# A change to a kernel

A Trainium2 kernel in Tile for eight cores. Each change is traced through the code before it is run; then its result is given, and at the end why.

## The kernel

This version passes the check below. Lines that stand in the diff are not repeated here, as marked.

~~~python
import concourse.bass as bass
import concourse.tile as tile
from concourse import mybir
from concourse.masks import make_identity
F32 = mybir.dt.float32
BF = mybir.dt.bfloat16
AF = mybir.ActivationFunctionType
OP = mybir.AluOpType
CORES = ("core_a", "core_b", "hbm")
EPS = 1e-5
SHIFT = 20.0
SCALE = 1.0 / (32.0 ** 0.5)
ROWS = [
    ("L0_xattn_ln1_s", 4), ("L0_xattn_ln1_b", 4), ("L0_xattn_b_qkv", 12),
    ("L0_xattn_ln2_s", 4), ("L0_xattn_ln2_b", 4), ("L0_xattn_b_q", 4), ("L0_xattn_b_kv", 8),
    ("L0_xattn_ln3_s", 4), ("L0_xattn_ln3_b", 4), ("L0_xattn_b1", 16),
    ("L1_xattn_theta_b", 1), ("L1_xattn_w_b", 2), ("L1_xattn_bn_gamma", 2),
    ("L1_xattn_bn_beta", 2), ("L1_xattn_bn_mean", 2), ("L1_xattn_bn_var", 2),
]
def input_shard_spec():
    return {
        "x": (CORES, None, None),
        "ctx_2048": (CORES, None, None),
        "mask_Bx1xSxS2_ff1": (CORES, None, None, None),
    }
def kernel(tc, ins, outs):
    nc = tc.nc
    out = outs[0]
    g = {k.replace("L0_xattn_", "").replace("L1_xattn_", "l1_"): v for k, v in ins.items()}
    with tc.sbuf_pool(name="const", bufs=1) as C, tc.sbuf_pool(name="big", bufs=1) as BIG, tc.sbuf_pool(name="work", bufs=2) as W, \
            tc.psum_pool(name="ps_sc", bufs=2) as PSC, tc.psum_pool(name="ps_cx", bufs=1) as PCX, tc.psum_pool(name="ps_dn", bufs=1) as PDN, \
# ... lines 32 to 137 stand in the diff
            ps = pj(BF, 1024)
            for kt in range(2):
                for qt in range(2):
# ... lines 141 to 147 stand in the diff
        q2T = C.tile([128, 4, 512], BF, name="q2T")
        k2T = C.tile([128, 4, 512], BF, name="k2T")
        v2 = C.tile([128, 4, 512], BF, name="v2")
        def projT(dst, m, w, c0, src, t0, n, bias, eng):
            ps = pj()
            for k in range(4):
                nc.tensor.matmul(ps[:, 0:n], lhsT=w[:, k, c0:c0 + 128], rhs=src[:, k, t0:t0 + n],
                                 start=(k == 0), stop=(k == 3))
            if eng == "act":
                nc.scalar.activation(dst[:, m, t0:t0 + n], ps[:, 0:n], AF.Identity, bias=bias)
            else:
                nc.vector.tensor_scalar(dst[:, m, t0:t0 + n], ps[:, 0:n], bias, None, op0=OP.add)
        def projN(dst, tt, w, c0, src, eng):
            ps = pj()
            for k in range(4):
                nc.tensor.matmul(ps[:], lhsT=src[:, k, tt * 128:(tt + 1) * 128], rhs=w[:, k, c0:c0 + 512],
                                 start=(k == 0), stop=(k == 3))
            if eng == "act":
# ... lines 166 to 176 stand in the diff
        onehot = C.tile([128, 4, 32], BF, name="onehot")
        nc.vector.memset(onehot[:], 0.0)
        nc.vector.memset(onehot[:, 0, :], 1.0)
        nc.vector.memset(onehot[:, 0, 1:4], 0.0)
        for j in range(1, 4):
            nc.vector.memset(onehot[:, j, j:j + 1], 1.0)
        sel = C.tile([128, 4, 128], BF, name="sel")
        for j in range(4):
# ... lines 185 to 247 stand in the diff
            nc.vector.tensor_tensor(out_bc[:], ps[:], bc[bname][:], op=OP.add)
        ctxT = C.tile([128, 4, 512], BF, name="ctxT")
        ctx2T = C.tile([128, 4, 512], BF, name="ctx2T")
        bao = C.tile([128, 512], BF, name="bao")
        bco = C.tile([128, 512], BF, name="bco")
        x1 = C.tile([128, 4, 512], BF, name="x1")
# ... lines 254 to 297 stand in the diff
            for f in range(16):
                ps = pj()
                for k in range(4):
# ... lines 301 to 306 stand in the diff
                for f in range(16):
                    nc.tensor.matmul(ps[:], lhsT=hT[:, f, tt * 128:(tt + 1) * 128], rhs=w2[:, f, :],
                                     start=(f == 0), stop=(f == 15))
                nc.vector.tensor_tensor(x1[:, tt, :], ps[:], x1[:, tt, :], op=OP.add)
        pgT = C.tile([128, 2, 256], BF, name="pgT")
        wwT = C.tile([128, 256], BF, name="wwT")
        bns = C.tile([128, 2], F32, name="bns")
        cst = C.tile([128, 2], F32, name="cst")
        thb = C.tile([128, 1], BF, name="thb")
        AT = C.tile([128, 2, 2, 256], BF, name="AT")
        ob = C.tile([128, 2, 2], F32, name="ob")
        def l1_weights():
            ps = pj(BF, 1024)
            for ct in range(2):
                for w in range(2):
# ... lines 322 to 337 stand in the diff
                nc.vector.tensor_scalar(wws[:, t, :], ww[:, t, :], bns[:, t:t + 1], None, op0=OP.mult)
            ps = pj(BF, 1024)
            for t in range(2):
# ... lines 341 to 348 stand in the diff
                    for ct in range(2):
                        nc.tensor.matmul(ps[:, mm * 256:(mm + 1) * 256],
                                         lhsT=c_sb[:, 2 * b + ct, m * 128:(m + 1) * 128], rhs=pgT[:, ct, :],
# ... lines 352 to 376 stand in the diff
            for t in range(2):
                ps = pj()
                for ct in range(2):
                    nc.tensor.matmul(ps[:], lhsT=AT[:, b, ct, t * 128:(t + 1) * 128], rhs=x1[:, 2 * b + ct, :],
                                     start=(ct == 0), stop=(ct == 1))
                nc.vector.scalar_tensor_tensor(y[:, t, :], ps[:], ob[:, b, t:t + 1], x1[:, 2 * b + t, :],
                                               op0=OP.add, op1=OP.add)
            with tc.collective(replica_groups=[list(range(8))], shared_outs=[every[b][:]], sems=1) as cc:
                (recv,) = cc.sems
                cc.remote_dma_broadcast_einops(every[b][:].rearrange("p r t n -> p r (t n)"),
                                               y[:].rearrange("p t n -> p (t n)"),
                                               remote_sem=recv, repeat="R p f -> S p R f")
                cc.wait_inc(recv, 16, acquire=[every[b][:]])
            ov = out.rearrange("(r b) (t p) n -> b r t p n", b=2, p=128)[b]
# ... lines 391 to 417 stand in the diff
~~~

## The check

Each version is built for the chip and then run in the instruction-level simulator with its race detector on. The run must end, and the outputs must be finite and agree with the reference within bounds. A version can fail by a data race, a semaphore race, a deadlock, NaN or inf, wrong values, a read of memory that it has not written, or a refusal by the build. The simulator fills memory that was never written with NaN and refuses most reads of bytes that still belong to an earlier tile. Tile gives a tile its slot at its first write; tiles of one tag take their slots in the order in which the code first writes them, while other ready work may be reordered; a deadlock over slots is found when the kernel is built.

## Change 1, to the kernel above

~~~diff
--- before.py
+++ after.py
@@ -32,106 +32,108 @@
             tc.psum_pool(name="ps_pj", bufs=2) as PPJ:
         def pj(dt=F32, w=512):
             return PPJ.tile([128, w], dt, name="pj", tag="pj")
+        nc.scalar.preload_act_table_set("natural_log_exp_and_others")
         x_sb = C.tile([128, 4, 512], BF, name="x_sb")
-        xv = ins["x"].rearrange("b (t p) h -> p (b t) h", p=128)
-        for t in range(4):
-            nc.sync.dma_start(out=x_sb[:, t, :], in_=xv[:, t, :])
-        rows = C.tile([128, 128], BF, name="rows")
-        nc.vector.memset(rows[:], 0.0)
+        xv = ins["x"].rearrange("b (t p) h -> p b t h", p=128)
+        for b in range(2):
+            nc.sync.dma_start(out=x_sb[:, 2 * b:2 * b + 2, :], in_=xv[:, b])
         rofs = {}
-        r = 0
-        for nm, n in ROWS:
-            rofs[nm.replace("L0_xattn_", "").replace("L1_xattn_", "l1_")] = r
-            nc.gpsimd.dma_start(out=rows[r:r + n, :], in_=ins[nm].rearrange("(j p) -> j p", p=128))
-            r += n
-        def wload(eng, nm, kt, n):
-            t = C.tile([128, kt, n], BF, name="w_" + nm)
-            eng.dma_start(out=t[:], in_=g[nm].rearrange("(k p) n -> p k n", p=128))
-            return t
+        rows = []
+        for gi_, names in enumerate((ROWS[:3], ROWS[3:])):
+            rt = C.tile([128, 128], BF, name=f"rows{gi_}")
+            nc.gpsimd.memset(rt[:], 0.0)
+            r = 0
+            for nm, n in names:
+                rofs[nm.replace("L0_xattn_", "").replace("L1_xattn_", "l1_")] = (gi_, r)
+                nc.scalar.dma_start(out=rt[r:r + n, :], in_=ins[nm].rearrange("(j p) -> j p", p=128))
+                r += n
+            rows.append(rt)
+        def kview(nm):
+            return g[nm].rearrange("(k p) n -> p k n", p=128)
         w_qkv = BIG.tile([128, 4, 1536], BF, name="w_qkv", tag="b0")
-        wq_v = g["w_qkv"].rearrange("(k p) n -> p k n", p=128)
         for c in range(3):
-            nc.sync.dma_start(out=w_qkv[:, :, c * 512:(c + 1) * 512], in_=wq_v[:, :, c * 512:(c + 1) * 512])
+            nc.sync.dma_start(out=w_qkv[:, :, c * 512:(c + 1) * 512], in_=kview("w_qkv")[:, :, c * 512:(c + 1) * 512])
         m1_nat = C.tile([128, 2, 256], BF, name="m1_nat")
-        nc.scalar.dma_start(out=m1_nat[:], in_=ins["mask_1x1xSxS2_fc1"].rearrange("a b (t p) k -> p (a b t) k", p=128))
+        nc.sync.dma_start(out=m1_nat[:], in_=ins["mask_1x1xSxS2_fc1"].rearrange("a b (t p) k -> p (a b t) k", p=128))
         c_sb = C.tile([128, 4, 512], BF, name="c_sb")
-        nc.scalar.dma_start(out=c_sb[:], in_=ins["ctx_2048"].rearrange("b (t p) h -> p (b t) h", p=128))
-        mB_nat = C.tile([128, 4, 256], BF, name="mB_nat")
-        nc.scalar.dma_start(out=mB_nat[:], in_=ins["mask_Bx1xSxS2_ff1"].rearrange("a b (t p) k -> p (a b t) k", p=128))
+        nc.sync.dma_start(out=c_sb[:], in_=ins["ctx_2048"].rearrange("b (t p) h -> p (b t) h", p=128))
         wA = BIG.tile([128, 4, 2048], BF, name="wA", tag="b1")
         w_kv, w_ao, w_q = wA[:, :, 0:1024], wA[:, :, 1024:1536], wA[:, :, 1536:2048]
-        nc.sync.dma_start(out=w_kv, in_=g["w_kv"].rearrange("(k p) n -> p k n", p=128))
-        nc.scalar.dma_start(out=w_ao, in_=g["w_ao"].rearrange("(k p) n -> p k n", p=128))
+        nc.sync.dma_start(out=w_kv, in_=kview("w_kv"))
+        nc.sync.dma_start(out=w_ao, in_=kview("w_ao"))
         bc = {}
         for nm, n in (("b_ao", 512), ("b_co", 512), ("b2", 512)):
             t = C.tile([128, n], BF, name="bc_" + nm)
-            nc.scalar.dma_start(out=t[:], in_=g[nm].rearrange("(a n) -> a n", a=1).broadcast_to([128, n]))
+            nc.sync.dma_start(out=t[:], in_=g[nm].rearrange("(a n) -> a n", a=1).broadcast_to([128, n]))
             bc[nm] = t
+        mB_nat = C.tile([128, 4, 256], BF, name="mB_nat")
+        nc.sync.dma_start(out=mB_nat[:], in_=ins["mask_Bx1xSxS2_ff1"].rearrange("a b (t p) k -> p (a b t) k", p=128))
+        nc.sync.dma_start(out=w_q, in_=kview("w_q"))
+        w_co = C.tile([128, 4, 512], BF, name="w_co")
+        nc.sync.dma_start(out=w_co[:], in_=kview("w_co"))
         bpg = C.tile([128, 256], BF, name="bpg")
-        nc.scalar.dma_start(out=bpg[:, 0:128], in_=g["l1_phi_b"].rearrange("(a n) -> a n", a=1).broadcast_to([128, 128]))
-        nc.scalar.dma_start(out=bpg[:, 128:256], in_=g["l1_g_b"].rearrange("(a n) -> a n", a=1).broadcast_to([128, 128]))
-        nc.sync.dma_start(out=w_q, in_=g["w_q"].rearrange("(k p) n -> p k n", p=128))
-        w_co = wload(nc.scalar, "w_co", 4, 512)
+        nc.sync.dma_start(out=bpg[:, 0:128], in_=g["l1_phi_b"].rearrange("(a n) -> a n", a=1).broadcast_to([128, 128]))
+        nc.sync.dma_start(out=bpg[:, 128:256], in_=g["l1_g_b"].rearrange("(a n) -> a n", a=1).broadcast_to([128, 128]))
         pgw = C.tile([128, 2, 256], BF, name="pgw")
-        nc.scalar.dma_start(out=pgw[:, 0, :], in_=g["l1_phi_w"][:, :])
-        nc.scalar.dma_start(out=pgw[:, 1, :], in_=g["l1_g_w"][:, :])
+        nc.sync.dma_start(out=pgw[:, 0, :], in_=g["l1_phi_w"][:, :])
+        nc.sync.dma_start(out=pgw[:, 1, :], in_=g["l1_g_w"][:, :])
         th_w = C.tile([128, 256], BF, name="th_w")
-        nc.scalar.dma_start(out=th_w[:], in_=g["l1_theta_w"][:, :])
+        nc.sync.dma_start(out=th_w[:], in_=g["l1_theta_w"][:, :])
         ww = C.tile([128, 2, 128], BF, name="ww")
-        nc.scalar.dma_start(out=ww[:], in_=g["l1_w_w"].rearrange("(t p) c -> p t c", p=128))
+        nc.sync.dma_start(out=ww[:], in_=g["l1_w_w"].rearrange("(t p) c -> p t c", p=128))
         w1 = C.tile([128, 4, 2048], BF, name="w1")
-        w1v = g["w1"].rearrange("(k p) n -> p k n", p=128)
         for c in range(2):
-            nc.sync.dma_start(out=w1[:, :, c * 1024:(c + 1) * 1024], in_=w1v[:, :, c * 1024:(c + 1) * 1024])
+            nc.sync.dma_start(out=w1[:, :, c * 1024:(c + 1) * 1024], in_=kview("w1")[:, :, c * 1024:(c + 1) * 1024])
         w2 = C.tile([128, 16, 512], BF, name="w2")
-        w2v = g["w2"].rearrange("(k p) n -> p k n", p=128)
         for c in range(2):
-            nc.sync.dma_start(out=w2[:, c * 8:(c + 1) * 8, :], in_=w2v[:, c * 8:(c + 1) * 8, :])
+            nc.sync.dma_start(out=w2[:, c * 8:(c + 1) * 8, :], in_=kview("w2")[:, c * 8:(c + 1) * 8, :])
         ident = C.tile([128, 128], BF, name="ident")
         make_identity(nc, ident[:])
         ones128 = C.tile([128, 128], BF, name="ones128")
         nc.vector.memset(ones128[:], 1.0)
         epsc = C.tile([128, 1], F32, name="epsc")
         nc.vector.memset(epsc[:], EPS)
-        vt = C.tile([128, 128], F32, name="vt")
-        ps = pj(BF, 1024)
-        nc.tensor.transpose(ps[:, 0:128], rows[:], ident[:])
-        nc.vector.tensor_copy(vt[:], ps[:, 0:128])
-        def vcol(nm, j=0):
-            o = rofs[nm] + j
-            return vt[:, o:o + 1]
-        def ln_norm(src, tiles, nm):
+        vts = [C.tile([128, 128], F32, name=f"vt{i}") for i in range(2)]
+        def load_vt(i):
+            ps = pj(BF, 1024)
+            nc.tensor.transpose(ps[:, 0:128], rows[i][:], ident[:])
+            nc.vector.tensor_copy(vts[i][:], ps[:, 0:128])
+        def vcol(nm, j=0, n=1):
+            gi, o = rofs[nm]
+            return vts[gi][:, o + j:o + j + n]
+        def ln_stats(src, tiles):
             n = len(tiles)
             st = W.tile([128, n, 6], F32, name="ln_st", tag="st")
             mv = W.tile([128, n, 2], F32, name="ln_mv", tag="mv")
             rs = W.tile([128, n, 1], F32, name="ln_rs", tag="rs")
-            xn = W.tile([128, n, 512], BF, name="ln_xn", tag="xn")
             for i, t in enumerate(tiles):
                 nc.vector.bn_stats(st[:, i, :], src[:, t, :])
                 nc.vector.bn_aggr(mv[:, i, :], st[:, i, :])
             nc.scalar.activation(rs[:], mv[:, :, 1:2], AF.Ln, bias=epsc[:, 0:1])
             nc.scalar.activation(rs[:], rs[:], AF.Exp, scale=-0.5)
+            return mv, rs
+        def ln_apply(src, tiles, mvrs):
+            mv, rs = mvrs
+            xn = W.tile([128, len(tiles), 512], BF, name="ln_xn", tag="xn")
             for i, t in enumerate(tiles):
                 nc.vector.tensor_scalar(xn[:, i, :], src[:, t, :], mv[:, i, 0:1], rs[:, i, :],
                                         op0=OP.subtract, op1=OP.mult)
             return xn
-        def ln_T(xn, n, dst, tok0, s_nm, b_nm):
-            w = n * 128
-            per = 1024 // w
-            for j0 in range(0, 4, per):
-                ps = pj(BF, 1024)
-                for jj in range(per):
-                    for i in range(n):
-                        o = jj * w + i * 128
-                        nc.tensor.transpose(ps[:, o:o + 128], xn[:, i, (j0 + jj) * 128:(j0 + jj + 1) * 128], ident[:])
-                for jj in range(per):
-                    j = j0 + jj
-                    nc.vector.tensor_scalar(dst[:, j, tok0:tok0 + w], ps[:, jj * w:(jj + 1) * w],
-                                            vcol(s_nm, j), vcol(b_nm, j), op0=OP.mult, op1=OP.add)
+        def ln_T(xn, dst, tok0, s_nm, b_nm):
+            ps = pj(BF, 1024)
+            for j in range(4):
+                for i in range(2):
+                    o = j * 256 + i * 128
+                    nc.tensor.transpose(ps[:, o:o + 128], xn[:, i, j * 128:(j + 1) * 128], ident[:])
+            for j in range(4):
+                nc.vector.tensor_scalar(dst[:, j, tok0:tok0 + 256], ps[:, j * 256:(j + 1) * 256],
+                                        vcol(s_nm, j), vcol(b_nm, j), op0=OP.mult, op1=OP.add)
         xT = W.tile([128, 4, 512], BF, name="xT", tag="xT")
+        sts = [ln_stats(x_sb, [2 * b, 2 * b + 1]) for b in range(2)]
+        xns = [ln_apply(x_sb, [2 * b, 2 * b + 1], sts[b]) for b in range(2)]
+        load_vt(0)
         for b in range(2):
-            xn1 = ln_norm(x_sb, [2 * b, 2 * b + 1], "1")
-            ln_T(xn1, 2, xT, b * 256, "ln1_s", "ln1_b")
+            ln_T(xns[b], xT, b * 256, "ln1_s", "ln1_b")
         mT_self = C.tile([128, 2, 256], BF, name="mT_self")
         mT_x = C.tile([128, 2, 2, 256], BF, name="mT_x")
         def mask_T(nat, t0, dst):
@@ -141,7 +143,6 @@
                     nc.tensor.transpose(ps[:, kt * 256 + qt * 128:kt * 256 + qt * 128 + 128],
                                         nat[:, t0 + qt, kt * 128:(kt + 1) * 128], ident[:])
             nc.vector.tensor_copy(dst, ps[:, 0:512].rearrange("p (k q) -> p k q", k=2))
-        mask_T(m1_nat, 0, mT_self[:])
         qT = C.tile([128, 4, 512], BF, name="qT")
         kT = C.tile([128, 4, 512], BF, name="kT")
         v = C.tile([128, 4, 512], BF, name="v")
@@ -166,11 +167,6 @@
                 nc.scalar.activation(dst[:, tt, :], ps[:], AF.Copy)
             else:
                 nc.vector.tensor_copy(dst[:, tt, :], ps[:])
-        for m in range(4):
-            projT(qT, m, w_qkv, m * 128, xT, 0, 512, vcol("b_qkv", m), "act")
-            projT(kT, m, w_qkv, 512 + m * 128, xT, 0, 512, vcol("b_qkv", 4 + m), "dve")
-        for tt in range(4):
-            projN(v, tt, w_qkv, 1024, xT, "act" if tt % 2 else "dve")
         chk = C.tile([128, 8], F32, name="chk")
         shift = C.tile([128, 1], F32, name="shift")
         nc.vector.memset(shift[:], -SHIFT)
@@ -185,63 +181,82 @@
             nc.vector.tensor_copy(sel[:, j, :].rearrange("p (h d) -> p h d", h=4),
                                   ident[:].rearrange("p (h d) -> p h d", h=4)[:, :, j:j + 1].broadcast_to([128, 4, 32]))
         cnt = {"u": 0, "g": 0}
-        def attn_hg(b, hg, q, k, vv, mT, num, den):
-            P = W.tile([128, 4, 2, 256], BF, name="P", tag="P", bufs=3)
-            for pr in range(2):
-                sc = PSC.tile([128, 2, 512], F32, name="sc", tag="sc")
-                for kt in range(2):
-                    for i in range(2):
-                        h0 = 32 * (2 * pr + i)
-                        nc.tensor.matmul(sc[:, i, kt * 256:(kt + 1) * 256],
-                                         lhsT=k[h0:h0 + 32, hg, b * 256 + kt * 128:b * 256 + kt * 128 + 128],
-                                         rhs=q[h0:h0 + 32, hg, b * 256:b * 256 + 256],
-                                         start=True, stop=True)
-                u = cnt["u"]
-                cnt["u"] += 1
-                Pv = P[:, 2 * pr:2 * pr + 2, :, :].rearrange("p h k q -> p h (k q)")
-                nc.scalar.activation(Pv, sc[:], AF.Exp, scale=SCALE, bias=shift[:, 0:1])
-                mb = mT.rearrange("p (o k) q -> p o (k q)", o=1).broadcast_to([128, 2, 512])
-                eng = nc.gpsimd if u % 4 == 3 else nc.vector
-                eng.tensor_tensor(Pv, Pv, mb, op=OP.mult)
-            cx = PCX.tile([128, 512], F32, name="cx", tag="cx")
-            for which in range(2):
-                for kt in range(2):
-                    for h in range(4):
-                        if which == 0:
-                            nc.tensor.matmul(cx[32 * h:32 * h + 32, 0:256],
-                                             lhsT=vv[:, b * 2 + kt, hg * 128 + h * 32:hg * 128 + h * 32 + 32],
-                                             rhs=P[:, h, kt, :], start=(kt == 0), stop=(kt == 1),
-                                             tile_position=(0, 32 * h))
-                        else:
-                            nc.tensor.matmul(den[32 * h:32 * h + 32, 0:256], lhsT=onehot[:, hg, :],
-                                             rhs=P[:, h, kt, :], start=(hg == 0 and kt == 0),
-                                             stop=(hg == 3 and kt == 1), tile_position=(0, 32 * h))
-            nc.scalar.activation(num[:, hg, :], cx[:, 0:256], AF.Copy)
+        pend = []
+        def flush():
+            todo, pend[:] = list(pend), []
+            for f in todo:
+                f()
         def attn(b, q, k, vv, mT, ctxT):
             num = W.tile([128, 4, 256], F32, name="num", tag="num")
             den = PDN.tile([128, 512], F32, name="den", tag="den")
+            def pv(hg, P):
+                cx = PCX.tile([128, 512], F32, name="cx", tag="cx")
+                for kt in range(2):
+                    for h in range(4):
+                        nc.tensor.matmul(cx[32 * h:32 * h + 32, 0:256],
+                                         lhsT=vv[:, b * 2 + kt, hg * 128 + h * 32:hg * 128 + h * 32 + 32],
+                                         rhs=P[:, h, kt, :], start=(kt == 0), stop=(kt == 1),
+                                         tile_position=(0, 32 * h))
+                for kt in range(2):
+                    for h in range(4):
+                        nc.tensor.matmul(den[32 * h:32 * h + 32, 0:256], lhsT=onehot[:, hg, :],
+                                         rhs=P[:, h, kt, :], start=(hg == 0 and kt == 0),
+                                         stop=(hg == 3 and kt == 1), tile_position=(0, 32 * h))
+                nc.scalar.activation(num[:, hg, :], cx[:, 0:256], AF.Copy)
+                if hg == 3:
+                    pend.append(fin1)
+            def fin1():
+                gi = cnt["g"]
+                cnt["g"] += 1
+                rc = W.tile([128, 256], F32, name="rc", tag="rc")
+                nc.vector.reciprocal(rc[:], den[:, 0:256])
+                rcb = W.tile([128, 256], BF, name="rcb", tag="rcb")
+                nc.scalar.activation(rcb[:], rc[:], AF.Copy, accum_out=chk[:, 2 * gi:2 * gi + 1])
+                junk = W.tile([128, 256], BF, name="junk", tag="junk")
+                nc.scalar.activation(junk[:], den[:, 0:256], AF.Copy, accum_out=chk[:, 2 * gi + 1:2 * gi + 2])
+                pend.append(lambda: fin2(rcb))
+            def fin2(rcb):
+                for h2 in range(2):
+                    ps = pj()
+                    for j in range(2):
+                        nc.tensor.matmul(ps[:, j * 256:(j + 1) * 256], lhsT=sel[:, 2 * h2 + j, :], rhs=rcb[:],
+                                         start=True, stop=True)
+                    nc.vector.tensor_tensor(ctxT[:, 2 * h2:2 * h2 + 2, b * 256:(b + 1) * 256],
+                                            ps[:].rearrange("p (j q) -> p j q", j=2), num[:, 2 * h2:2 * h2 + 2, :],
+                                            op=OP.mult)
             for hg in range(4):
-                attn_hg(b, hg, q, k, vv, mT, num, den)
-            gi = cnt["g"]
-            cnt["g"] += 1
-            rc = W.tile([128, 256], F32, name="rc", tag="rc")
-            nc.vector.reciprocal(rc[:], den[:, 0:256])
-            rcb = W.tile([128, 256], BF, name="rcb", tag="rcb")
-            nc.scalar.activation(rcb[:], rc[:], AF.Copy, accum_out=chk[:, 2 * gi:2 * gi + 1])
-            junk = W.tile([128, 256], BF, name="junk", tag="junk")
-            nc.scalar.activation(junk[:], den[:, 0:256], AF.Copy, accum_out=chk[:, 2 * gi + 1:2 * gi + 2])
-            for h2 in range(2):
-                ps = pj()
-                for j in range(2):
-                    nc.tensor.matmul(ps[:, j * 256:(j + 1) * 256], lhsT=sel[:, 2 * h2 + j, :], rhs=rcb[:],
-                                     start=True, stop=True)
-                nc.vector.tensor_tensor(ctxT[:, 2 * h2:2 * h2 + 2, b * 256:(b + 1) * 256],
-                                        ps[:].rearrange("p (j q) -> p j q", j=2), num[:, 2 * h2:2 * h2 + 2, :],
-                                        op=OP.mult)
+                P = W.tile([128, 4, 2, 256], BF, name="P", tag="P", bufs=3)
+                for pr in range(2):
+                    sc = PSC.tile([128, 2, 512], F32, name="sc", tag="sc")
+                    for kt in range(2):
+                        for i in range(2):
+                            h0 = 32 * (2 * pr + i)
+                            nc.tensor.matmul(sc[:, i, kt * 256:(kt + 1) * 256],
+                                             lhsT=k[h0:h0 + 32, hg, b * 256 + kt * 128:b * 256 + kt * 128 + 128],
+                                             rhs=q[h0:h0 + 32, hg, b * 256:b * 256 + 256],
+                                             start=True, stop=True)
+                    u = cnt["u"]
+                    cnt["u"] += 1
+                    Pv = P[:, 2 * pr:2 * pr + 2, :, :].rearrange("p h k q -> p h (k q)")
+                    nc.scalar.activation(Pv, sc[:], AF.Exp, scale=SCALE, bias=shift[:, 0:1])
+                    yield
+                    mb = mT.rearrange("p (o k) q -> p o (k q)", o=1).broadcast_to([128, 2, 512])
+                    eng = nc.gpsimd if u % 4 == 2 else nc.vector
+                    eng.tensor_tensor(Pv, Pv, mb, op=OP.mult)
+                    flush()
+                pend.append(lambda hg=hg, P=P: pv(hg, P))
+        def weave(main, slots):
+            slots = list(slots)
+            for i, _ in enumerate(main):
+                for f in (slots[i] if i < len(slots) else []):
+                    f[1]()
+            for sl in slots[i + 1:]:
+                for f in sl:
+                    f[1]()
         def fold_bias(w, bname, voff, out_bc):
             br = W.tile([128, 4, 128], BF, name="br", tag="br")
             for k in range(4):
-                nc.vector.tensor_scalar(br[:, k, :], ones128[:], vcol(voff[0], voff[1] + k), None, op0=OP.mult)
+                nc.gpsimd.tensor_scalar(br[:, k, :], ones128[:], vcol(voff[0], voff[1] + k), None, op0=OP.mult)
             ps = pj()
             for k in range(4):
                 nc.tensor.matmul(ps[:], lhsT=br[:, k, :], rhs=w[:, k, :], start=(k == 0), stop=(k == 3))
@@ -254,44 +269,38 @@
         x1T = W.tile([128, 4, 512], BF, name="x1T", tag="xT")
         x2T = W.tile([128, 4, 512], BF, name="x2T", tag="xT")
         cT = C.tile([128, 4, 512], BF, name="cT")
-        def out_proj(src, w, res, dst, b):
-            for tt in (2 * b, 2 * b + 1):
-                ps = pj()
-                for k in range(4):
-                    nc.tensor.matmul(ps[:], lhsT=src[:, k, tt * 128:(tt + 1) * 128], rhs=w[:, k, :],
-                                     start=(k == 0), stop=(k == 3))
-                nc.vector.tensor_tensor(dst[:, tt, :], ps[:], res[:, tt, :], op=OP.add)
+        def out_proj_tt(src, w, res, dst, tt):
+            ps = pj()
+            for k in range(4):
+                nc.tensor.matmul(ps[:], lhsT=src[:, k, tt * 128:(tt + 1) * 128], rhs=w[:, k, :],
+                                 start=(k == 0), stop=(k == 3))
+            nc.vector.tensor_tensor(dst[:, tt, :], ps[:], res[:, tt, :], op=OP.add)
         def add_bias(dst, src, bcast, b):
             nc.gpsimd.tensor_tensor(dst[:, 2 * b:2 * b + 2, :], src[:, 2 * b:2 * b + 2, :],
                                     bcast[:].rearrange("p (o n) -> p o n", o=1).broadcast_to([128, 2, 512]), op=OP.add)
-        def self_attn(b):
-            attn(b, qT, kT, v, mT_self[:], ctxT)
-        def cross_q(b):
-            out_proj(ctxT, w_ao, x_sb, x1, b)
-            xn = ln_norm(x1, [2 * b, 2 * b + 1], "2")
-            add_bias(x1, x1, bco, b)
-            ln_T(xn, 2, x1T, b * 256, "ln2_s", "ln2_b")
-            for m in range(4):
-                projT(q2T, m, w_q, m * 128, x1T, b * 256, 256, vcol("b_q", m), "dve")
-        def cross_kv():
-            for j0 in range(0, 4, 2):
-                ps = pj(BF, 1024)
-                for jj in range(2):
-                    for t in range(4):
-                        nc.tensor.transpose(ps[:, jj * 512 + t * 128:jj * 512 + t * 128 + 128],
-                                            c_sb[:, t, (j0 + jj) * 128:(j0 + jj + 1) * 128], ident[:])
-                nc.vector.tensor_copy(cT[:, j0:j0 + 2, :], ps[:].rearrange("p (j t) -> p j t", j=2))
-            for m in range(4):
-                projT(k2T, m, w_kv, m * 128, cT, 0, 512, vcol("b_kv", m), "dve")
-            for tt in range(4):
-                projN(v2, tt, w_kv, 512, cT, "dve")
-        def cross_attn(b):
-            attn(b, q2T, k2T, v2, mT_x[:, b, :, :], ctx2T)
-        def mlp_in(b):
-            out_proj(ctx2T, w_co, x1, x1, b)
-            xn = ln_norm(x1, [2 * b, 2 * b + 1], "3")
-            add_bias(x1, x1, bc["b2"], b)
-            ln_T(xn, 2, x2T, b * 256, "ln3_s", "ln3_b")
+        def post_chain(b, src, w, res, dst, xT_, s_nm, b_nm, bcast):
+            st = {}
+            tl = [2 * b, 2 * b + 1]
+            def norm():
+                st["x"] = ln_apply(dst, tl, st["s"])
+                add_bias(dst, dst, bcast, b)
+            return [
+                (520, lambda: out_proj_tt(src, w, res, dst, tl[0])),
+                (520, lambda: out_proj_tt(src, w, res, dst, tl[1])),
+                (0, lambda: st.__setitem__("s", ln_stats(dst, tl))),
+                (0, norm),
+                (900, lambda: ln_T(st["x"], xT_, b * 256, s_nm, b_nm)),
+            ]
+        def proj_list(ms, *args):
+            return [(130 * 4 * args[5] // 256, lambda m=m: projT(args[0], m, args[1], args[2] + m * 128, args[3], args[4], args[5],
+                                                       vcol(args[6], args[7] + m), args[8])) for m in ms]
+        def cT_part(j0):
+            ps = pj(BF, 1024)
+            for jj in range(2):
+                for t in range(4):
+                    nc.tensor.transpose(ps[:, jj * 512 + t * 128:jj * 512 + t * 128 + 128],
+                                        c_sb[:, t, (j0 + jj) * 128:(j0 + jj + 1) * 128], ident[:])
+            nc.vector.tensor_copy(cT[:, j0:j0 + 2, :], ps[:].rearrange("p (j t) -> p j t", j=2))
         hT = C.tile([128, 16, 512], BF, name="hT")
         def mlp1(b):
             t0 = b * 256
@@ -301,6 +310,7 @@
                     nc.tensor.matmul(ps[:, 0:256], lhsT=w1[:, k, f * 128:(f + 1) * 128], rhs=x2T[:, k, t0:t0 + 256],
                                      start=(k == 0), stop=(k == 3))
                 nc.scalar.activation(hT[:, f, t0:t0 + 256], ps[:, 0:256], AF.Gelu_apprx_tanh, bias=vcol("b1", f))
+                yield
         def mlp2(b):
             for tt in (2 * b, 2 * b + 1):
                 ps = pj()
@@ -322,16 +332,12 @@
                     nc.tensor.transpose(ps[:, ct * 256 + w * 128:ct * 256 + w * 128 + 128],
                                         pgw[:, w, ct * 128:(ct + 1) * 128], ident[:])
             nc.vector.tensor_copy(pgT[:], ps[:, 0:512].rearrange("p (c o) -> p c o", c=2))
-            o = rofs["l1_bn_var"]
-            nc.scalar.activation(bns[:], vt[:, o:o + 2], AF.Ln, bias=epsc[:, 0:1])
+            nc.scalar.activation(bns[:], vcol("l1_bn_var", 0, 2), AF.Ln, bias=epsc[:, 0:1])
             nc.scalar.activation(bns[:], bns[:], AF.Exp, scale=-0.5)
-            o = rofs["l1_bn_gamma"]
-            nc.vector.tensor_tensor(bns[:], bns[:], vt[:, o:o + 2], op=OP.mult)
-            o, o2 = rofs["l1_w_b"], rofs["l1_bn_mean"]
-            nc.vector.tensor_tensor(cst[:], vt[:, o:o + 2], vt[:, o2:o2 + 2], op=OP.subtract)
+            nc.vector.tensor_tensor(bns[:], bns[:], vcol("l1_bn_gamma", 0, 2), op=OP.mult)
+            nc.vector.tensor_tensor(cst[:], vcol("l1_w_b", 0, 2), vcol("l1_bn_mean", 0, 2), op=OP.subtract)
             nc.vector.tensor_tensor(cst[:], cst[:], bns[:], op=OP.mult)
-            o = rofs["l1_bn_beta"]
-            nc.vector.tensor_tensor(cst[:], cst[:], vt[:, o:o + 2], op=OP.add)
+            nc.vector.tensor_tensor(cst[:], cst[:], vcol("l1_bn_beta", 0, 2), op=OP.add)
             nc.vector.tensor_copy(thb[:], vcol("l1_theta_b"))
             wws = C.tile([128, 2, 128], BF, name="wws")
             for t in range(2):
@@ -341,8 +347,11 @@
                 nc.tensor.transpose(ps[:, t * 128:(t + 1) * 128], wws[:, t, :], ident[:])
             nc.vector.tensor_copy(wwT[:], ps[:, 0:256])
         def l1_ctx(b):
-            pg = W.tile([128, 4, 256], BF, name="pg", tag="pg")
-            for m2 in range(2):
+            st = {}
+            def pgm(m2):
+                if m2 == 0:
+                    st["pg"] = W.tile([128, 4, 256], BF, name="pg", tag="pg")
+                pg = st["pg"]
                 ps = pj()
                 for mm in range(2):
                     m = m2 * 2 + mm
@@ -352,25 +361,31 @@
                                          start=(ct == 0), stop=(ct == 1))
                 nc.vector.tensor_tensor(pg[:, m2 * 2:m2 * 2 + 2, :], ps[:].rearrange("p (m o) -> p m o", m=2),
                                         bpg[:].rearrange("p (a o) -> p a o", a=1).broadcast_to([128, 2, 256]), op=OP.add)
-            ps = pj()
-            for m in range(4):
-                nc.tensor.matmul(ps[:, 0:128], lhsT=pg[:, m, 128:256], rhs=pg[:, m, 0:128],
-                                 start=(m == 0), stop=(m == 3))
-            MT = W.tile([128, 128], BF, name="MT", tag="MT")
-            nc.vector.tensor_scalar(MT[:], ps[:, 0:128], 1.0 / 512.0, None, op0=OP.mult)
-            ps = pj()
-            nc.tensor.matmul(ps[:, 0:256], lhsT=MT[:], rhs=wwT[:], start=True, stop=True)
-            U = W.tile([128, 256], BF, name="U", tag="U")
-            nc.vector.tensor_copy(U[:], ps[:, 0:256])
-            ps = pj()
-            for t in range(2):
-                nc.tensor.matmul(ps[:, t * 256:(t + 1) * 256], lhsT=th_w[:, t * 128:(t + 1) * 128], rhs=U[:],
-                                 start=True, stop=True)
-            nc.vector.tensor_copy(AT[:, b, :, :], ps[:].rearrange("p (t o) -> p t o", t=2))
-            ps = pj()
-            for t in range(2):
-                nc.tensor.matmul(ps[:, t:t + 1], lhsT=U[:, t * 128:(t + 1) * 128], rhs=thb[:], start=True, stop=True)
-            nc.vector.tensor_tensor(ob[:, b, :], ps[:, 0:2], cst[:], op=OP.add)
+            def mt():
+                pg = st["pg"]
+                ps = pj()
+                for m in range(4):
+                    nc.tensor.matmul(ps[:, 0:128], lhsT=pg[:, m, 128:256], rhs=pg[:, m, 0:128],
+                                     start=(m == 0), stop=(m == 3))
+                st["MT"] = W.tile([128, 128], BF, name="MT", tag="MT")
+                nc.vector.tensor_scalar(st["MT"][:], ps[:, 0:128], 1.0 / 512.0, None, op0=OP.mult)
+            def uu():
+                ps = pj()
+                nc.tensor.matmul(ps[:, 0:256], lhsT=st["MT"][:], rhs=wwT[:], start=True, stop=True)
+                st["U"] = W.tile([128, 256], BF, name="U", tag="U")
+                nc.vector.tensor_copy(st["U"][:], ps[:, 0:256])
+            def at():
+                U = st["U"]
+                ps = pj()
+                for t in range(2):
+                    nc.tensor.matmul(ps[:, t * 256:(t + 1) * 256], lhsT=th_w[:, t * 128:(t + 1) * 128], rhs=U[:],
+                                     start=True, stop=True)
+                nc.vector.tensor_copy(AT[:, b, :, :], ps[:].rearrange("p (t o) -> p t o", t=2))
+                ps = pj()
+                for t in range(2):
+                    nc.tensor.matmul(ps[:, t:t + 1], lhsT=U[:, t * 128:(t + 1) * 128], rhs=thb[:], start=True, stop=True)
+                nc.vector.tensor_tensor(ob[:, b, :], ps[:, 0:2], cst[:], op=OP.add)
+            return [(520, lambda: pgm(0)), (520, lambda: pgm(1)), (250, mt), (130, uu), (350, at)]
         every = [BIG.tile([128, 8, 2, 512], BF, name=f"every{b}", tag=f"b{b}") for b in range(2)]
         def final(b):
             y = W.tile([128, 2, 512], BF, name="y", tag="y")
@@ -391,27 +406,63 @@
             for rr in range(8):
                 eng = nc.sync if rr % 2 == 0 else nc.scalar
                 eng.dma_start(out=ov[rr].rearrange("t p n -> p t n"), in_=every[b][:, rr, :, :])
-        self_attn(0)
-        fold_bias(w_ao, "b_ao", ("b_qkv", 8), bao)
-        for b in range(2):
-            add_bias(x_sb, x_sb, bao, b)
-        for b in range(2):
-            mask_T(mB_nat, 2 * b, mT_x[:, b, :, :])
-        fold_bias(w_co, "b_co", ("b_kv", 4), bco)
-        cross_kv()
-        cross_q(0)
-        self_attn(1)
-        cross_attn(0)
-        cross_q(1)
-        l1_weights()
-        l1_ctx(0)
-        l1_ctx(1)
-        mlp_in(0)
-        cross_attn(1)
-        mlp1(0)
-        mlp2(0)
-        final(0)
-        mlp_in(1)
-        mlp1(1)
-        mlp2(1)
-        final(1)
+        def pT(dst, m, c0, bias, eng):
+            return (1040, lambda: projT(dst, m, w_qkv, c0 + m * 128, xT, 0, 512, bias, eng))
+        def pN(dst, tt, w, c0, src, eng):
+            return (1040, lambda: projN(dst, tt, w, c0, src, eng))
+        ET = mybir.EngineType
+        with tc.manual_schedule(engines={ET.PE, ET.Activation, ET.DVE, ET.Pool}):
+            qk = []
+            for m in range(4):
+                qk.append(pT(qT, m, 0, vcol("b_qkv", m), "act"))
+                qk.append(pT(kT, m, 512, vcol("b_qkv", 4 + m), "dve"))
+            vs = [pN(v, tt, w_qkv, 1024, xT, "act" if tt % 2 else "dve") for tt in range(4)]
+            for f in qk[:2]:
+                f[1]()
+            mask_T(m1_nat, 0, mT_self[:])
+            load_vt(1)
+            x1T = W.tile([128, 4, 512], BF, name="x1T", tag="xT")
+            kv = [(900, lambda: cT_part(0)), (900, lambda: cT_part(2))]
+            kv += [(1040, lambda m=m: projT(k2T, m, w_kv, m * 128, cT, 0, 512, vcol("b_kv", m), "act")) for m in range(4)]
+            kv += [pN(v2, tt, w_kv, 512, cT, "act" if tt % 2 else "dve") for tt in range(4)]
+            def xres(b):
+                add_bias(x_sb, x_sb, bao, b)
+            Q, K = qk[0::2], qk[1::2]
+            weave(attn(0, qT, kT, v, mT_self[:], ctxT),
+                  [[Q[1], vs[0]], [K[1], vs[1]], [Q[2]], [K[2]], [Q[3]], [K[3]], [vs[2]], [vs[3]]])
+            chA = post_chain(0, ctxT, w_ao, x_sb, x1, x1T, "ln2_s", "ln2_b", bco)
+            q2A = [(520, lambda m=m: projT(q2T, m, w_q, m * 128, x1T, 0, 256, vcol("b_q", m), "act")) for m in range(4)]
+            fao = (1040, lambda: fold_bias(w_ao, "b_ao", ("b_qkv", 8), bao))
+            fco = (1040, lambda: fold_bias(w_co, "b_co", ("b_kv", 4), bco))
+            weave(attn(1, qT, kT, v, mT_self[:], ctxT),
+                  [[fao, (0, lambda: xres(0)), (0, lambda: xres(1)), kv[0]], [kv[1]], [fco], [chA[0], chA[1], chA[2]],
+                   [chA[3], kv[2], kv[3]], [chA[4]], q2A[:2], q2A[2:]])
+            for b in range(2):
+                mask_T(mB_nat, 2 * b, mT_x[:, b, :, :])
+            chB = post_chain(1, ctxT, w_ao, x_sb, x1, x1T, "ln2_s", "ln2_b", bco)
+            q2B = [(520, lambda m=m: projT(q2T, m, w_q, m * 128, x1T, 256, 256, vcol("b_q", m), "act")) for m in range(4)]
+            l0 = l1_ctx(0)
+            l1 = l1_ctx(1)
+            weave(attn(0, q2T, k2T, v2, mT_x[:, 0, :, :], ctx2T),
+                  [[kv[6]], [kv[7]], [kv[4]], [chB[0], chB[1], chB[2]], [chB[3], kv[5]], [chB[4]], q2B[:2] + [(700, l1_weights)], q2B[2:]])
+            x2T = W.tile([128, 4, 512], BF, name="x2T", tag="xT")
+            chA = post_chain(0, ctx2T, w_co, x1, x1, x2T, "ln3_s", "ln3_b", bc["b2"])
+            weave(attn(1, q2T, k2T, v2, mT_x[:, 1, :, :], ctx2T),
+                  [[kv[8]], [kv[9]], [l0[0], l0[1]], [chA[0], chA[1], chA[2]], [chA[3], l0[2], l1[0]], [chA[4], l0[3]],
+                   [l1[1], l0[4]], [l1[2], l1[3]]])
+            chB = post_chain(1, ctx2T, w_co, x1, x1, x2T, "ln3_s", "ln3_b", bc["b2"])
+            m1a = mlp1(0)
+            flush()
+            l1[4][1]()
+            next(m1a)
+            flush()
+            next(m1a)
+            next(m1a)
+            flush()
+            weave(m1a, [[chB[0]], [], [chB[1]], [], [chB[2]], [chB[3]], [], [], [chB[4]]])
+            mlp2(0)
+            final(0)
+            for _ in mlp1(1):
+                pass
+            mlp2(1)
+            final(1)
~~~

### Trace

1. Hunks in order.
 - Prologue: an ACT table preload; x in two DMAs; `rows` split into two tiles, zeroed by Pool and loaded from the ACT queue rather than Pool; nearly all weight loads moved to SP; `vt` split into `vts`; `ln_norm` split into `ln_stats`/`ln_apply`.
 - The early `mask_T` and projections move later.
 - Attention becomes a generator with `pend`/`flush`, touching P (3 slots), `num` (2), `cx` (1), `den` (1), `sc` (2), `pj` (2).
 - `fold_bias` uses Pool; the chains become lists of lambdas; `mlp1` yields; `l1_ctx` returns five closures.
 - The tail is hand-ordered under `tc.manual_schedule`, with `x1T` and `x2T` made again under tag `xT` (2 slots).

2. Row indices. Group 0 holds 4+4+12 = 20 rows. Group 1 holds 4+4+4+8+4+4+16+1+2+2+2+2+2 = 55. Both fit in 128, and `rofs` stores `(gi_, r)`, which `vcol` unpacks. The full memset precedes the row DMAs on the same tile, and Tile orders that overlap. No unwritten partition reaches the transpose.

3. Does moving the row DMAs to ACT introduce a cast? The Trainium skill's DMA page ties casts to Pool. The previous code loads `b_ao`, `b2`, `l1_phi_b` and `x` into BF tiles from SP or ACT, which would be refused were they fp32. The moved rows are parameters of the same families (`b_qkv`, `b1`, `l1_theta_b`), along with norm scales and batch-norm vectors. Their declared dtype is not printed; those siblings point to bf16. This stays a small residue.

4. x view: `xv[:, b]` is [128, 2, 512], and `x_sb[:, 2*b:2*b+2, :]` is the same shape. Tile index 2b+t matches the former `(b t)`.

5. Layer norm slots. Two `ln_stats` calls take both slots of `st`, `mv`, `rs`; two `ln_apply` calls take both `xn` slots, read by `ln_T` before any further allocation. `load_vt(0)` is written before `ln_T` reads `vcol("ln1_s")`. `ln_T` uses columns 0..1023 of a BF tile of 1024, which is 2 KiB, one bank.

6. First weave. Eight yields, one per (hg, pr), each after Exp and before the mask multiply. Q[0], K[0] and `mT_self` are written first. hg=1 scores come after slot 1, which has done Q[1], K[1]; hg=2 after slot 3, with Q[2], K[2]; hg=3 after slot 5, with Q[3], K[3]. `pv(0)` is appended after hg=0's second flush and runs in the flush after slot 2; it needs v tiles 0 and 1, from slots 0 and 1. vs[2] and vs[3] come in slots 6 and 7, before attn(1) uses them.

7. Can `den`, with one slot, deadlock under a fixed engine order? At the end of attn(0), pend = [pv(3)]. In the next weave flush 0 runs pv(3) and appends fin1; flush 1 runs fin1, the last reader of the old `den`, and appends fin2; then pv(0) is appended. Flush 2 runs fin2, then pv(0), the first write of the new `den`. The reader is emitted before the new writer. `num` has two slots and fin2 reads the old one before pv(0) writes the new. Closed.

8. P, three slots: when hg's P is first written, pv(hg-1) is pending and pv(hg-2) has been emitted, so two are live. `cx`, `sc` and each `pj` have their reader emitted before the next same-slot writer. Every wait in these groups points to an earlier emission, so in-order engines form no cycle here.

9. Second weave. Is ctxT batch 0 complete before chA[0] in slot 3? fin2 ran in flush 2, before the fourth yield. fao and both xres calls are in slot 0, before chA reads `x_sb`. fco, in slot 2, precedes chA[3], which reads `bco`. `load_vt(1)` came earlier, covering `b_kv`, `b_q`, `ln2_s`. chA[4] in slot 5 writes x1T; q2A reads it in slots 6 and 7.

10. Third weave. k2T m=0,1 were made in the second. kv[4] is m=2, in slot 2, before hg=2; kv[5] is m=3, in slot 4, before hg=3. kv[6], kv[7] are v2 tiles 0 and 1, in slots 0 and 1, before pv(0) in flush 2. chB[0] in slot 3 follows fin2 of the self attention for batch 1. chB[4] in slot 5 writes x1T columns 256..511; q2B follows in 6 and 7. `l1_weights` is in slot 6. `mT_x` is written before the weave.

11. Fourth weave. kv[8], kv[9] in slots 0 and 1 give v2 tiles 2 and 3. `l0[0]` uses pgT, ready. chA[0] in slot 3 follows fin2 for ctx2T batch 0. `l1[0]` takes the second `pg` slot; l0 and l1 closures keep separate `st`. `l0[4]` is in slot 6, `l1[3]` in slot 7.

12. Tag `xT` sees five `tile()` calls. The two older `x1T`/`x2T` are never written, hence take no slot. The written ones are xT, x1T, then x2T, whose first write (fourth weave, slot 5) follows xT's last readers, K[3] and vs[3] in the first weave. `mlp1` reads `x2T` by closure after the rebinding.

13. Tail. flush runs pv(3); `l1[4]`; one `mlp1` trip; flush runs fin1; two trips; flush runs fin2 and completes ctx2T batch 1. Thirteen trips remain; chB sits at slots 0, 2, 4, 5, 8 of the weave, so all run. `mlp2(0)` follows all 16 hT tiles. `mlp1(1)` follows chB[4]. `cnt["g"]` reaches 4, so `chk` columns 0..7 fit.

14. Operand rules. Pool `tensor_scalar` in `fold_bias` touches ones128, vts and br, all SBUF; PSUM, which the skill says Pool cannot touch, is not involved. `den` accumulates per quadrant with one start each at hg=0, kt=0, and `cx` is another pool's bank, so no start clears a live group.

15. Final under manual order: ACT output DMAs of `final(0)` precede `mlp1(1)` on ACT and wait for the broadcasts of all cores, each sent after `mlp2(0)` alone. No core needs another's `mlp1(1)` first. `every[0]` reuses w_qkv's slot and `every[1]` wA's; all their readers are emitted earlier.

16. Growth is 256 B in `rows` and 512 B in `vts`, which is small. The riskiest new access is `den`'s first write in the next attention, closed by fin1 in flush 1 ahead of pv(0) in flush 2. The dtype of the moved rows is the only unseen residue. The forecast is a pass.

Verdict before the run: it passes the check (chance of passing: 79 in 100).

### Result

The version passed the check.

## Why change 1 passed

A near version read memory that it had not written, or went out of bounds:

~~~text
concourse.bass_interp.WorkerFailure: Worker process crashed during simulation: 1 (exit code 1), 2 (exit code 1), 3 (exit code 1), 4 (exit code 1), 5 (exit code 1), 6 (exit code 1), 7 (exit code 1), 8 (exit code 1)
Worker 1 raised RuntimeError: Attempt to read data for sbuf tensor kT_245 (id: 41) accessed memory that's uninitialized
(The other workers' errors are in this exception's `raised`, and on stderr.)
~~~

From that version to this one (the hunks that bear on the fault; 2 others are left out):

~~~diff
--- before.py
+++ after.py
@@ -240,22 +240,18 @@
                     Pv = P[:, 2 * pr:2 * pr + 2, :, :].rearrange("p h k q -> p h (k q)")
                     nc.scalar.activation(Pv, sc[:], AF.Exp, scale=SCALE, bias=shift[:, 0:1])
-                    flush()
                     yield
                     mb = mT.rearrange("p (o k) q -> p o (k q)", o=1).broadcast_to([128, 2, 512])
                     eng = nc.gpsimd if u % 4 == 2 else nc.vector
                     eng.tensor_tensor(Pv, Pv, mb, op=OP.mult)
+                    flush()
                 pend.append(lambda hg=hg, P=P: pv(hg, P))
-        def weave(main, fillers, per):
-            fillers = list(fillers)
-            i = 0
-            acc = 0.0
-            for _ in main:
-                acc += per
-                while i < len(fillers) and acc >= fillers[i][0] * 0.5:
-                    acc -= fillers[i][0]
-                    fillers[i][1]()
-                    i += 1
-            for f in fillers[i:]:
-                f[1]()
+        def weave(main, slots):
+            slots = list(slots)
+            for i, _ in enumerate(main):
+                for f in (slots[i] if i < len(slots) else []):
+                    f[1]()
+            for sl in slots[i + 1:]:
+                for f in sl:
+                    f[1]()
         def fold_bias(w, bname, voff, out_bc):
             br = W.tile([128, 4, 128], BF, name="br", tag="br")
@@ -432,11 +428,14 @@
             def xres(b):
                 add_bias(x_sb, x_sb, bao, b)
-            weave(attn(0, qT, kT, v, mT_self[:], ctxT), vs[:2] + qk[2:] + vs[2:], 1350.0)
+            Q, K = qk[0::2], qk[1::2]
+            weave(attn(0, qT, kT, v, mT_self[:], ctxT),
+                  [[Q[1], vs[0]], [K[1], vs[1]], [Q[2]], [K[2]], [Q[3]], [K[3]], [vs[2]], [vs[3]]])
             chA = post_chain(0, ctxT, w_ao, x_sb, x1, x1T, "ln2_s", "ln2_b", bco)
             q2A = [(520, lambda m=m: projT(q2T, m, w_q, m * 128, x1T, 0, 256, vcol("b_q", m), "act")) for m in range(4)]
-            F = [kv[0], (1040, lambda: fold_bias(w_ao, "b_ao", ("b_qkv", 8), bao)), (0, lambda: xres(0)), (0, lambda: xres(1)),
-                 kv[1], (1040, lambda: fold_bias(w_co, "b_co", ("b_kv", 4), bco)), kv[2], chA[0], chA[1], kv[3], chA[2], kv[4], chA[3], kv[5],
-                 chA[4], kv[6]] + q2A + kv[7:]
-            weave(attn(1, qT, kT, v, mT_self[:], ctxT), F, 1600.0)
+            fao = (1040, lambda: fold_bias(w_ao, "b_ao", ("b_qkv", 8), bao))
+            fco = (1040, lambda: fold_bias(w_co, "b_co", ("b_kv", 4), bco))
+            weave(attn(1, qT, kT, v, mT_self[:], ctxT),
+                  [[fao, (0, lambda: xres(0)), (0, lambda: xres(1)), kv[0]], [kv[1]], [fco], [chA[0], chA[1], chA[2]],
+                   [chA[3], kv[2], kv[3]], [chA[4]], q2A[:2], q2A[2:]])
             for b in range(2):
                 mask_T(mB_nat, 2 * b, mT_x[:, b, :, :])
~~~

The easiest place to break was the order of hand-placed projections against the attention generator. `attn` writes the scores of group `hg` from `k[h0:h0 + 32, hg, ...]`, and `qT`, `kT` columns for m = 1 to 3 are now written inside the `weave` that drives it.

The line that keeps it right is `[[Q[1], vs[0]], [K[1], vs[1]], [Q[2]], [K[2]], [Q[3]], [K[3]], [vs[2]], [vs[3]]]`. The generator yields twice per group, so slots 0 and 1 run before group 1's first score, slots 2 and 3 before group 2's, slots 4 and 5 before group 3's.

The near version drove the fillers by a budget: `acc += per` with 1350.0 against items of 1040, in the order `vs[:2] + qk[2:] + vs[2:]`. Its loop runs an item once `acc` reaches half of the item's cost, so the first trip ran `vs[0]` and the second ran `vs[1]` and `qk[2]`, the `qT` projection at m = 1. `qk[3]`, which writes `kT` at m = 1, ran only on the third trip, after group 1 had read it. Its message, `sbuf tensor kT_245 ... uninitialized`, fits that read; it names the tensor, not the column.

The rule comes from the code and the message: a tile read is tied only to writes already emitted, so a reader emitted first sees unwritten bytes.

On a chip. No chip run of this version is shown, and a pass in the simulator leaves that open.

The trace in hindsight. The forecast was right. Step 6 decided it: it placed Q and K for groups 1, 2 and 3 before each group's scores, an order that the near version did not keep for `kT` at m = 1; step 10 did the same for `k2T`. Recounted, 20 and 55 rows, eight yields and thirteen remaining `mlp1` trips hold. Step 8 holds too: pv(hg-2) is emitted in the first flush of hg-1, so when hg's Exp first writes its P, only pv(hg-1) is pending and two of the three slots are live. Step 3 rested on a guess about the unprinted dtype, which the pass settles, along with the builder's acceptance of the Pool `tensor_scalar`.

To carry over. When work is interleaved by hand with a generator, count the yields and check that every column a later trip reads is written in a slot emitted before that trip, rather than trusting a cost budget to keep the order.
